# A change to a kernel

A Trainium2 kernel in raw Bass. Each change is traced through the code before it is run; then its result is given, and at the end why.

## The inputs

From the reference program:

~~~python
kernel_name = 'mk_macaron_d1_jaxref_r4_5a853a'
_drawn_inputs = setup_inputs
def setup_inputs(seed: int=0):
    np.random.seed(seed)
    _w = jnp.asarray
    def _L0_attn_setup():
        import jax, jax.numpy as jnp
        import numpy as np
        B, S, D, H = (2, 512, 256, 16)
        HD = D // H
        key = jax.random.key(seed)
        ks = jax.random.split(key, 5)
        return {'x': jax.random.normal(ks[0], (B, S, D), dtype=jnp.float32), 'qkv_w': jax.random.normal(ks[1], (3 * D, D), dtype=jnp.float32) * (1.0 / np.sqrt(D)), 'qkv_b': jax.random.normal(ks[2], (3 * D,), dtype=jnp.float32) * 0.02, 'proj_w': jax.random.normal(ks[3], (D, D), dtype=jnp.float32) * (1.0 / np.sqrt(D)), 'proj_b': jax.random.normal(ks[4], (D,), dtype=jnp.float32) * 0.02}
    _L0_attn_in = _L0_attn_setup()
    def _L0_ffn_setup():
        import jax, jax.numpy as jnp
        import numpy as np
        TOP_K = 4
        CAP_FACTOR = 4
        def swiglu(x, w1, w2, w3):
            return jax.nn.silu(x @ w1) * (x @ w3) @ w2
        key = jax.random.key(seed)
        ks = jax.random.split(key, 8)
        B, S, D, H, E = (2, 512, 256, 128, 32)
        Hs = 2 * H
        sd = lambda *sh: 1.0 / np.sqrt(sh[-2])
        x = jax.random.normal(ks[0], (B, S, D), dtype=jnp.float32)
        Wg = jax.random.normal(ks[1], (D, E), dtype=jnp.float32) * (1.0 / np.sqrt(D))
        W1 = jax.random.normal(ks[2], (E, D, H), dtype=jnp.float32) * (1.0 / np.sqrt(D))
        W3 = jax.random.normal(ks[3], (E, D, H), dtype=jnp.float32) * (1.0 / np.sqrt(D))
        W2 = jax.random.normal(ks[4], (E, H, D), dtype=jnp.float32) * (1.0 / np.sqrt(H))
        Ws1 = jax.random.normal(ks[5], (D, Hs), dtype=jnp.float32) * (1.0 / np.sqrt(D))
        Ws3 = jax.random.normal(ks[6], (D, Hs), dtype=jnp.float32) * (1.0 / np.sqrt(D))
        Ws2 = jax.random.normal(ks[7], (Hs, D), dtype=jnp.float32) * (1.0 / np.sqrt(Hs))
        return {'x': x, 'Wg': Wg, 'W1': W1, 'W2': W2, 'W3': W3, 'Ws1': Ws1, 'Ws2': Ws2, 'Ws3': Ws3}
    _L0_ffn_in = _L0_ffn_setup()
    _d = {'L0_attn_x': _L0_attn_in['x'], 'L0_attn_qkv_w': _L0_attn_in['qkv_w'], 'L0_attn_qkv_b': _L0_attn_in['qkv_b'], 'L0_attn_proj_w': _L0_attn_in['proj_w'], 'L0_attn_proj_b': _L0_attn_in['proj_b'], 'L0_ffn_Wg': _L0_ffn_in['Wg'], 'L0_ffn_W1': _L0_ffn_in['W1'], 'L0_ffn_W2': _L0_ffn_in['W2'], 'L0_ffn_W3': _L0_ffn_in['W3'], 'L0_ffn_Ws1': _L0_ffn_in['Ws1'], 'L0_ffn_Ws2': _L0_ffn_in['Ws2'], 'L0_ffn_Ws3': _L0_ffn_in['Ws3']}
    _x0 = _d['L0_attn_x']
    _d['L0_attn_x'] = jax.random.normal(jax.random.fold_in(jax.random.key(seed), 1), (1, 4096, 256), dtype=_x0.dtype)
    del _x0
    return _d
def setup_inputs(seed=0):
    import zlib
    import numpy as np
    out = dict(_drawn_inputs(seed))
    spreads = {}
    factors = {'L0_attn_proj_b': 3.162}
    for name, (base, spread) in spreads.items():
        noise = np.random.default_rng([zlib.crc32(name.encode()), seed]).standard_normal(out[name].shape)
        drawn = base * np.exp(spread * noise) if base else spread * noise
        out[name] = jnp.asarray(drawn.astype(out[name].dtype))
    for name, factor in factors.items():
        out[name] = (out[name] * factor).astype(out[name].dtype)
    return out
~~~

## The kernel

This version passes the check below. Parts that the changes do not touch are left out, as marked.

~~~python
import numpy as np
import concourse.bass as bass
from concourse import mybir
from contextlib import ExitStack
F32 = mybir.dt.float32
BF16 = mybir.dt.bfloat16
F16 = mybir.dt.float16
I32 = mybir.dt.int32
ACT = mybir.ActivationFunctionType
ALU = mybir.AluOpType
AX = mybir.AxisListType.X
P = 128
T = 4096
D = 256
DC = D // P
NT = T // P
E = 32
H = 128
HS = 256
HSC = HS // P
TOPK = 4
CAP = 4 * T * TOPK // E
NJ = T * TOPK // P + E
NW = (NJ - 4) // 4
# ... lines 25 to 27 left out
BLK = 512
NB = T // BLK
TPB = BLK // P
NH = 16
HD = D // NH
SCALE = HD ** -0.5
NPART = 2
NSHIFT = 3
# ... lines 36 to 38 left out
STEP0 = 1024.0
# ... lines 40 to 50 left out
    def sem(name):
        if name not in made:
            made[name] = nc.alloc_semaphore(f"{stage}_{name}")
        return made[name]
# ... lines 55 to 57 left out
        self.eng, self.sem, self.n, self.base = eng, sem, 0, 0
# ... lines 59 to 70 left out
        chain.base = chain.base + i * each
# ... lines 72 to 74 left out
        c.base = 0
# ... lines 76 to 96 left out
def build(nc, a, out):
    ctx = ExitStack()
    with ctx:
        sem = semaphores(nc, "k", None)
        def sb(name, shape, dt, c=ctx):
            return c.enter_context(nc.sbuf_tensor(name, shape, dt))
# ... lines 103 to 111 left out
        WE = sb("WE", [P, E, WCOLS], F32)
        RA = sb("RA", [P, NT * D], F32)
        RB = sb("RB", [P, NT * D], F32)
        X = RA[:, :].rearrange("p (t d) -> p t d", t=NT)
        XNT = RB[:, :].rearrange("p (b c q) -> p b c q", b=NB, c=DC)
        spare = WE[:, :, :].rearrange("p e w -> p (e w)")
        V = spare[:, 0:NT * D].rearrange("p (t d) -> p t d", t=NT)
        ops = spare[:, NT * D:2 * NT * D].bitcast(F16).rearrange("p (n t) -> p n t", n=4)
        hd_early = ops[:, 0:2, :].rearrange("p n t -> p (n t)").bitcast(F32).rearrange("p (b c q) -> p b c q", b=EARLY, c=DC)
        hd_in = [sem(f"hd{b}") for b in range(NB)]
        spare = spare[:, 2 * NT * D:]
        series_room = spare[:, 0:T // 2]
        norms = series_room[0:NH, :].bitcast(BF16)
        pwt = spare[:, T // 2:T // 2 + DC * D].rearrange("p (c d) -> p c d", c=DC)
        out_bias = spare[:, T // 2 + DC * D:T // 2 + (DC + 1) * D]
        spare = spare[:, T // 2 + (DC + 1) * D:]
        ident = sb("ident", [P, P], F32)
        with nc.Block() as block:
# ... lines 130 to 137 left out
            def _(pool):
                pool.memset(ident[:, :], 0.0).then_inc(sem("ident0"), 1)
                pool.wait_ge(sem("ident0"), 1)
                pool.affine_select(out=ident[:, :], in_=ident[:, :], compare_op=ALU.not_equal, fill=1.0,
                                   base=0, pattern=[[-1, P]], channel_multiplier=1).then_inc(sem("ident0"), 1)
# ... lines 143 to 151 left out
def ffn(nc, a, L, env):
    sb, pb = env["sb"], env["pb"]
    X, XNT, WE, ident = env["X"], env["XNT"], env["WE"], env["ident"]
    xn_d, pair_d = env["xn_d"], env["pair_d"]
    with ExitStack() as keep:
        sem = semaphores(nc, f"f{L}", keep)
# ... lines 158 to 162 left out
        ws2 = room[:, 2 * DC * HS:].rearrange("p (c d) -> p c d", c=HSC)
# ... lines 164 to 177 left out
def route(nc, a, L, sem, sb, pb, X, XNT, WE, env, ident, xn_d, slot_token, tile_expert, pair_slot,
          A2, TW, slot8, room):
    U = 4
# ... lines 181 to 184 left out
    hd, hd_early, hd_in, pwt, head_d = XNT, env["hd_early"], env["hd_in"], env["pwt"], env["head_d"]
    with ExitStack() as c:
# ... lines 187 to 201 left out
        base = sb(f"base{L}", [P, E], F32, c)
# ... lines 203 to 251 left out
        with nc.Block() as block:
# ... lines 253 to 270 left out
                sp.wait_ge(env["sem"]("gap_row"), 16)
            @block.gpsimd
            def _(pool):
                own = Chain(pool, sem("pool"))
# ... lines 275 to 289 left out
                pool.affine_select(out=earlier[:, :], in_=earlier[:, :], compare_op=ALU.is_gt, fill=0.0,
                                   base=0, pattern=[[1, P]], channel_multiplier=-1).then_inc(sem("consts"), 1)
                pool.affine_select(out=upto[:, 0:E], in_=upto[:, 0:E], compare_op=ALU.is_ge, fill=0.0,
                                   base=0, pattern=[[1, E]], channel_multiplier=-1).then_inc(sem("consts"), 1)
                pool.affine_select(out=upto[:, E:2 * E], in_=upto[:, E:2 * E], compare_op=ALU.is_gt, fill=0.0,
                                   base=0, pattern=[[1, E]], channel_multiplier=-1).then_inc(sem("consts"), 1)
# ... lines 296 to 428 left out
            def _(v):
                own = Chain(v, sem("dve"))
# ... lines 431 to 436 left out
                        v.wait_ge(env["sem"](f"x_in{t // TPB}"), 16)
# ... lines 438 to 544 left out
def experts(nc, a, L, sem, sb, pb, WE, ident, xn_d, pair_d, slot_token, tile_expert,
            slot_key, slot_weight, slot8, pair_weight, ws1, ws3, ws2, env):
    U = 4
    gathered = [env["sem"](f"gathered{u}") for u in range(U)]
    with ExitStack() as c:
# ... lines 550 to 553 left out
        gate = sb(f"gate{L}", [P, 2, P], F32, c)
        hid = sb(f"hid{L}", [P, U, P], F32, c)
# ... lines 556 to 561 left out
        with nc.Block() as block:
# ... lines 563 to 578 left out
            def _(pe):
# ... lines 580 to 589 left out
                def up(j):
                    pe.wait_ge(sem("chosen"), j + 1)
                    pe.wait_ge(sem("xgt_ready"), j + 1)
                    if j >= 2:
                        pe.wait_ge(sem("hid_ready"), j - 1)
                    for n in range(2):
                        for c in range(DC):
                            last = pe.matmul(psH[j % 2][:, n * P:(n + 1) * P], chosen[:, j % 2, c, n, :],
                                             xgt[:, j % 2, c * P:(c + 1) * P], start=(c == 0), stop=(c == DC - 1))
                    last.then_inc(sem("up"), 1)
# ... lines 600 to 617 left out
            def _(v):
# ... lines 619 to 640 left out
                        v.wait_ge(sem("up"), j - 1)
# ... lines 642 to 646 left out
                        v.wait_ge(sem("up"), j - 1)
                    v.tensor_copy(xgt[:, j % 2, :], psX[j % 2][:, :]).then_inc(sem("xgt_ready"), 1)
                def hidden(j):
                    v.wait_ge(sem("gated"), j + 1)
                    if j >= U:
                        v.wait_ge(sem("down"), j - U + 1)
                    v.tensor_tensor(hid[:, j % U, :], gate[:, j % 2, :], psH[j % 2][:, P:], ALU.mult)\
                     .then_inc(sem("hid_ready"), 1)
# ... lines 655 to 664 left out
            def _(act):
                for u in range(U):
                    act.sem_inc(sem(f"stored{u}"), 16)
                def step(j, s, lap):
                    if has(j, 1, NJ):
                        act.wait_ge(sem("up"), j + 2)
                        if has(j, -1, NJ):
                            act.wait_ge(sem("hid_ready"), j)
                        act.activation(gate[:, (s + 1) % 2, :], psH[(s + 1) % 2][:, 0:P], ACT.Silu).then_inc(sem("gated"), 1)
                    if has(j, -1, NJ):
                        act.wait_ge(sem("down"), j)
                        act.wait_ge(sem(f"stored{(s - 1) % U}"), lap(-1) * 16 + 16)
                        act.activation(ob[:, (s - 1) % U, :], psO[(s - 1) % 2][:, :], ACT.Copy).then_inc(sem("ob_ready"), 1)
                skewed(act, NJ, U, step)
            @block.sync
            def _(sp):
                sp.dma_start(ws1, a["Ws1"].rearrange("(c p) h -> p c h", p=P)).then_inc(sem("ws"), 16)
                sp.dma_start(ws3, a["Ws3"].rearrange("(c p) h -> p c h", p=P)).then_inc(sem("ws"), 16)
                sp.dma_start(ws2, a["Ws2"].rearrange("(c p) d -> p c d", p=P)).then_inc(sem("ws"), 16)
# ... lines 684 to 690 left out
def combine(nc, a, L, sem, sb, pb, X, XNT, pair_d, pair_slot, pair_weight, ws1, ws3, ws2, env):
    out = env["out"]
    AHEAD = 12
    FIRST = 3
    YS = AHEAD * TOPK
    y_in = [env["sem"](f"rows_in{s}") for s in range(AHEAD)]
    with ExitStack() as c:
        near = sb(f"Y{L}", [P, 4 * TOPK, D], F32, c)
        wide = env["WE"][:, :, :].rearrange("p e w -> p (e w)")
        hid = wide[:, 0:NB * HSC * BLK].rearrange("p (b m q) -> p b m q", b=NB, m=HSC)
# ... lines 701 to 706 left out
        psB = [pb(f"psB{i}_{L}", [P, BLK], F32, c) for i in range(HSC)]
        psZ = [pb(f"psZ{i}_{L}", [P, D], F32, c) for i in range(TPB)]
        def adding(s):
            return [t for t in range(NT) if t + max(6 - t // TPB, 0) == s]
        with nc.Block() as block:
# ... lines 712 to 718 left out
            def _(pool):
                pool.sem_inc(sem("y_used"), YS)
                for t in range(NT):
                    pool.wait_ge(sem("y_used"), (t + 1) * TOPK)
                    carried(pool, sem("seen_pool"))
                    for k in range(TOPK):
                        s = t % AHEAD * TOPK + k
                        pool.indirect_dma_start(row(s), None, pair_d,
                                                bass.IndirectOffsetOnAxis(ap=pair_slot[:, t, k:k + 1], axis=0))\
                            .then_inc(y_in[t % AHEAD], 16)
            @block.tensor
            def _(pe):
                def up(b, piece):
                    m, right = piece // 2, piece % 2
                    if b >= 1:
                        pe.wait_ge(sem(("s_gate", "s_side")[right]), (b - 1) * HSC + (m + 1))
                    ps, w = ((psA, ws1), (psB, ws3))[right]
                    for c in range(DC):
                        last = pe.matmul(ps[m][:, :], w[:, c, m * P:(m + 1) * P], XNT[:, b, c, :],
                                         start=(c == 0), stop=(c == DC - 1))
                    last.then_inc(sem("s_up"), 1)
                def down(t):
                    b, u = t // TPB, t % TPB
                    if u == 0:
                        pe.wait_ge(sem("s_hid"), (b + 1) * HSC)
# ... lines 744 to 758 left out
            def _(act):
                def half(b, m):
                    act.wait_ge(sem("s_up"), b * 2 * HSC + 2 * m + 1)
                    act.activation(hid[:, b, m, :], psA[m][:, :], ACT.Silu).then_inc(sem("s_gate"), 1)
                    act.wait_ge(sem("s_up"), b * 2 * HSC + 2 * m + 2)
                    act.activation(side[:, b, m, :], psB[m][:, :], ACT.Copy).then_inc(sem("s_side"), 1)
                for b in range(FIRST):
                    for m in range(HSC):
                        half(b, m)
                for b in range(NB):
                    for u in range(TPB):
                        t = b * TPB + u
                        act.wait_ge(sem("z_ready"), t + 1)
                        if u == 0:
                            act.wait_ge(sem("s_hid"), (b + 1) * HSC)
                        act.activation(Z[:, t, :], psZ[u][:, :], ACT.Copy, scale=0.5).then_inc(sem("z_kept"), 1)
                        if u % 2 == 1 and b + FIRST < NB:
                            half(b + FIRST, u // 2)
            @block.vector
            def _(v):
                def hidden(b):
                    for m in range(HSC):
                        v.wait_ge(sem("s_gate"), b * HSC + (m + 1))
                        v.wait_ge(sem("s_side"), b * HSC + (m + 1))
                        v.tensor_tensor(hid[:, b, m, :], hid[:, b, m, :], side[:, b, m, :], ALU.mult).then_inc(sem("s_hid"), 1)
                def gathered(t, k):
                    s = t % AHEAD * TOPK + k
                    v.wait_ge(y_in[t % AHEAD], 16 * TOPK * (t // AHEAD + 1))
                    v.scalar_tensor_tensor(X[:, t, :], row(s), pair_weight[:, t, k:k + 1],
                                           X[:, t, :], ALU.mult, ALU.add).then_inc(sem("y_used"), 1)
                    v.wait_ge(sem("y_used"), t * TOPK + k + (YS + 1))
                def shared(t):
                    v.wait_ge(sem("z_kept"), t + 1)
                    v.tensor_tensor(X[:, t, :], Z[:, t, :], X[:, t, :], ALU.add).then_inc(sem("z_added"), 1)
                for s in range(NT):
                    for k in range(TOPK):
                        gathered(s, k)
                    if s % 3 == 2 and s // 3 < NB:
                        hidden(s // 3)
                    for t in adding(s):
                        shared(t)
def attention(nc, a, env):
    sem, sb, pb = env["heads_sem"], env["sb"], env["pb"]
    X, V, ops, spare, ident = env["X"], env["V"], env["ops"], env["spare"], env["ident"]
    part_d, shift_d, head_d = env["part_d"], env["shift_d"], env["head_d"]
    Q, K = [ops[:, 2 * r, :] for r in range(2)], [ops[:, 2 * r + 1, :] for r in range(2)]
    exact_shift(nc, sem, sb, pb, ident, env["safe"], part_d, shift_d, Q[0])
    attend(nc, sem, sb, pb, Q, K, V, X, env["RB"], env["series_room"], spare, env["out_bias"], part_d, shift_d, head_d,
           env["hd_early"], env["hd_in"])
def balance_weights(v, link, raw, bias, square_sum, span, expo_i, expo_f, power, scaled):
    HB = 2 * D // P // 2
    link(v.tensor_tensor(span[:, :], bias[:, :], bias[:, :], ALU.mult))
    link(v.scalar_tensor_tensor(span[:, :], square_sum[:, :], float(D), span[:, :], ALU.mult, ALU.add))
    link(v.tensor_scalar(expo_i[:, :], span[:, :].bitcast(I32), 23, None, ALU.arith_shift_right))
    link(v.tensor_copy(expo_f[:, :], expo_i[:, :]))
    link(v.scalar_tensor_tensor(expo_f[:, 0:HB], expo_f[:, HB:], 2.0, expo_f[:, 0:HB], ALU.add, ALU.subtract))
    link(v.tensor_copy(expo_i[:, 0:HB], expo_f[:, 0:HB]))
    link(v.tensor_scalar(expo_i[:, 0:HB], expo_i[:, 0:HB], 2, None, ALU.arith_shift_right))
    link(v.tensor_copy(expo_f[:, 0:HB], expo_i[:, 0:HB]))
    link(v.tensor_scalar(expo_f[:, 0:HB], expo_f[:, 0:HB], 60.0, -60.0, ALU.min, ALU.max))
    link(v.tensor_scalar(power[:, 0:HB], expo_f[:, 0:HB], 2.0 ** 23, 127.0 * 2 ** 23, ALU.mult, ALU.add))
    link(v.tensor_scalar(power[:, HB:], expo_f[:, 0:HB], -2.0 ** 23, 127.0 * 2 ** 23, ALU.mult, ALU.add))
    link(v.tensor_tensor(bias[:, :], bias[:, :], power[:, :].bitcast(F32), ALU.mult))
    for b in range(2 * HB):
        v.tensor_scalar(raw[:, b, :], raw[:, b, :], power[:, b:b + 1].bitcast(F32), None, ALU.mult).then_inc(scaled, 1)
def combine_project(nc, a, f_sem, sb, pb, X, XNT, pair_d, pair_slot, pair_weight, ws1, ws3, ws2, ident, env):
    AHEAD = 4
    YS = AHEAD * TOPK
    NE = 2 * D // P
    NQ, NW = 3 * D // P, 4 * D // P
    ORDER = (6, 7, 4, 5, 0, 1, 2, 3)
    QB = 3
    LAG = TPB + 3
    SLOTS = NT + LAG + 1
    y_in = [env["sem"](f"y_in{s}") for s in range(YS)]
    sem = env["heads_sem"]
    V, ops, spare, norms = env["V"], env["ops"], env["spare"], env["norms"]
    Q, K = [ops[:, 2 * r, :] for r in range(2)], [ops[:, 2 * r + 1, :] for r in range(2)]
    steps = norms[0:NSHIFT, 0:BLK].bitcast(F16)
    LOADED = {NB // 2 - 1: slice(0, T // 2), NB - 2: slice(T // 2, T - BLK), NB - 1: slice(T - BLK, T)}
    pwt, out_bias = env["pwt"], env["out_bias"]
    query_norm, key_norm, key_mean, safe = env["query_norm"], env["key_norm"], env["key_mean"], env["safe"]
# ... lines 841 to 847 stand in the diff
    def output(b, i):
        return b * (NE + 2) + i
    with ExitStack() as c:
# ... lines 851 to 866 stand in the diff
        expo_i = sb("expo_i", [P, NE], I32, c)
        expo_f = sb("expo_f", [P, NE], F32, c)
        power = sb("power", [P, NE], I32, c)
        bias = sb("bias", [P, NE], F32, c)
        vbias = sb("vbias", [P, DC], F32, c)
        heads = sb("heads", [P, 2, NH], BF16, c)
        zero = sb("zero_shift", [NH, BLK], F16, c)
        key_sum = sb("key_sum", [P, 2, NB], F32, c)
        mean_f = sb("mean_f", [P, 2], F32, c)
        mean_sq = sb("mean_sq", [P, 2], BF16, c)
# ... lines 877 to 883 stand in the diff
        psT = pb("psTa", [P, 2, DC, P], F32, c)
        psQ = [pb(f"psQ{i}", [P, BLK], F32, c) for i in range(QB)]
        psV = pb("psV", [P, D], F32, c)
        with nc.Block() as block:
            @block.sync
            def _(sp):
                sp.dma_start(raw[:, 0:NQ, :], a["qkv_w"].rearrange("(b p) d -> p b d", p=P)).then_inc(sem("raw"), 16)
                sp.dma_start(raw[:, NQ:, :], a["proj_w"].rearrange("(b p) d -> p b d", p=P)).then_inc(sem("raw"), 16)
                sp.dma_start(bias[:, :], a["qkv_b"][0:2 * D].rearrange("(b p) -> p b", p=P),
                             allow_slow_non_contiguous=True).then_inc(sem("bias"), 16)
                sp.dma_start(vbias[:, :], a["qkv_b"][2 * D:3 * D].rearrange("(c p) -> p c", p=P),
                             allow_slow_non_contiguous=True).then_inc(sem("vbias"), 16)
                sp.dma_start(out_bias[:, :], a["proj_b"].partition_broadcast(P)).then_inc(sem("pbias"), 16)
                sp.wait_ge(sem("steps"), 2)
                for r in range(2):
                    for n in range(2):
                        at = n * HALF_ROWS + SHIFT_ROW
                        sp.dma_start(K[r][at:at + NSHIFT, :].rearrange("s (b t) -> s b t", t=BLK),
                                     steps.unsqueeze(1).to_broadcast([NSHIFT, NB, BLK])).then_inc(sem("steps_out"), 16)
                sp.wait_ge(sem("zeroed"), 1)
                for n in (0, 2):
                    sp.dma_start(shift_d[n].rearrange("h (b t) -> h b t", t=BLK),
                                 zero[:, :].unsqueeze(1).to_broadcast([NH, NB, BLK])).then_inc(sem("zeros_out"), 16)
                    for h in range(2):
                        sp.dma_start(Q[0][h * HALF_ROWS + SHIFT_ROW + n:h * HALF_ROWS + SHIFT_ROW + n + 1, :]
                                     .rearrange("h (b t) -> h b t", t=BLK),
                                     zero[0:1, :].unsqueeze(1).to_broadcast([1, NB, BLK])).then_inc(sem("zeros_out"), 16)
                for b in range(NB):
                    w = slice(b * BLK, (b + 1) * BLK)
                    for e in range(NE):
                        sp.wait_ge(sem("split"), b * NE + (e + 1))
# ... lines 915 to 918 left out
                            sp.wait_ge(sem(f"part_stored{e}"), 16 * (b + 1))
                        load_parts(sp, Q[0], K[0], part_d, 0, sem("first_ops"), LOADED[b])
                sp.wait_ge(sem("first_ops"), 16 * 12 * len(LOADED))
                for e in range(NE):
                    sp.wait_ge(sem(f"part_stored{e}"), 16 * NB)
                sp.wait_ge(sem("zeros_out"), 16 * 6)
# ... lines 925 to 943 stand in the diff
                        s = t % AHEAD * TOPK + k
# ... lines 945 to 953 stand in the diff
                    m, side = piece // 2, piece % 2
                    if side == 0 and b * HSC + m >= 1:
                        pe.wait_ge(f_sem("s_gate"), b * HSC + m)
                    if side == 1 and b * HSC + m >= 1:
                        pe.wait_ge(f_sem("s_hid"), b * HSC + m)
                    ps, w = ((psA, ws1), (psB, ws3))[side]
                    for c in range(DC):
                        last = pe.matmul(ps[:, :], w[:, c, m * P:(m + 1) * P], XNT[:, b, c, :],
                                         start=(c == 0), stop=(c == DC - 1))
                    last.then_inc(f_sem("s_up"), 1)
                def down(t):
                    b, u = t // TPB, t % TPB
                    if u == 0:
                        pe.wait_ge(f_sem("s_hid"), (b + 1) * HSC)
# ... lines 968 to 974 stand in the diff
                    pe.wait_ge(sem("xn_ready"), b * TPB + 2 * pair + 2)
                    if 2 * b + pair >= 1:
                        pe.wait_ge(sem("xnt_ready"), 2 * b + pair)
                    for u in range(2):
                        for c in range(DC):
                            last = pe.transpose(psT[:, u, c, :], xn[:, 2 * pair + u, c * P:(c + 1) * P], ident[:, :])
                    last.then_inc(sem("turned"), 1)
                def value(b, u):
# ... lines 983 to 986 left out
                    for c in range(DC):
                        last = pe.matmul(psV[:, :], xnt[:, c, u * P:(u + 1) * P], wt[:, c, 2 * D:],
                                         start=(c == 0), stop=(c == DC - 1))
                    last.then_inc(sem("v_in"), 1)
                def bank(b, i):
# ... lines 992 to 994 left out
                    return psQ[n % QB]
                def query_key(b, e):
                    ps = bank(b, e)
                    pe.wait_ge(sem("xnt_ready"), 2 * b + 2)
                    for c in range(DC):
                        last = pe.matmul(ps[:, :], wt[:, c, e * P:(e + 1) * P], xnt[:, c, :],
# ... lines 1001 to 1006 stand in the diff
                        for i in range(2):
# ... lines 1008 to 1043 stand in the diff
                    if following is not None and following[1] == 0:
                        turn(following[0], 0)
                pe.wait_ge(sem("mean_sq"), 1)
                for b in range(2):
                    last = pe.matmul(psV[0:NH, 0:1], heads[:, b, :], mean_sq[:, b:b + 1], start=(b == 0), stop=(b == 1))
                last.then_inc(sem("mean_in"), 1)
                pe.wait_ge(sem("worst"), 1)
                pe.transpose(psV[0:1, 0:NH], worst[:, :], ident[0:NH, 0:NH]).then_inc(sem("worst_row"), 1)
            @block.scalar
            def _(act):
                def gated(b, m):
                    act.wait_ge(f_sem("s_up"), b * 2 * HSC + 2 * m + 1)
                    if b * HSC + m >= 1:
                        act.wait_ge(f_sem("s_hid"), b * HSC + m)
                    act.activation(gate[:, :], psA[:, :], ACT.Silu).then_inc(f_sem("s_gate"), 1)
                def turned(b, pair):
                    act.wait_ge(sem("turned"), 2 * b + pair + 1)
                    if b >= 1 and pair == 0:
                        act.wait_ge(sem("q_in"), b * NE)
                        act.wait_ge(sem("v_in"), b * TPB)
                    act.activation(xnt[:, :, 2 * pair * P:2 * (pair + 1) * P].rearrange("p c (u t) -> p u c t", u=2),
                                   psT[:, :, :, :], ACT.Copy).then_inc(sem("xnt_ready"), 1)
                def split(b, e):
                    n = output(b, e)
                    act.wait_ge(sem("q_in"), b * NE + e + 1)
                    if b >= 1:
                        act.wait_ge(sem(f"part_stored{e}"), 16 * b)
                        act.wait_ge(sem("measured"), 2 * (b - 1) + e // 2 + 1)
                    total = key_sum[:, e - 2, b:b + 1] if e >= 2 else None
                    act.activation(parts[:, e, 0, :], psQ[n % QB][:, :], ACT.Identity, bias=bias[:, e:e + 1],
                                   accum_out=total).then_inc(sem("high"), 1)
# ... lines 1075 to 1091 stand in the diff
                        b = s // TPB - 1
                        act.wait_ge(sem("var"), b + 1)
                        act.activation(dev[:, b * TPB:(b + 1) * TPB], var[:, b * TPB:(b + 1) * TPB], ACT.Sqrt).then_inc(sem("dev"), 1)
                    if now is not None and now[1] == 0:
                        turned(now[0], 1)
                    if past is not None and past[1] == 0:
                        b = past[0]
                        act.wait_ge(sem("norm_out"), 2 * b + 1)
                        if b == 0:
# ... lines 1101 to 1108 stand in the diff
                        act.activation(V[:, b * TPB + i, :], psV[:, :], ACT.Copy).then_inc(sem("v_out"), 1)
                        split(b, i)
                        squared(b, i)
                    following = projecting(s + 1)
                    if following is not None and following[1] == 0:
                        turned(following[0], 0)
                def shifted(half):
                    w = slice(half * WIDE, (half + 1) * WIDE)
                    act.activation(shift[:, w], norms[:, w], ACT.Sqrt, scale=far[:, :]).then_inc(sem("shifts"), 1)
                    act.wait_ge(sem("shifts"), half + 1)
                    act.dma_start(shift_d[1][:, w], shift[:, w]).then_inc(sem("shift_out"), 16)
                    for h in range(2):
                        at = h * HALF_ROWS + SHIFT_ROW + 1
                        act.dma_start(Q[0][at:at + 1, w], shift[h:h + 1, w]).then_inc(sem("shift_out"), 16)
                act.wait_ge(sem("norm_kept"), NB)
                act.wait_ge(f_sem("z_ready"), NT)
# ... lines 1125 to 1127 left out
                act.activation(most[:, :], long[:, :], ACT.Sqrt, scale=far[:, :]).then_inc(sem("bounded"), 1)
                act.activation(below[:, :], low[:, :], ACT.Sqrt).then_inc(sem("bounded"), 1)
                shifted(1)
            @block.vector
            def _(v):
                own = Chain(v, sem("dve"))
# ... lines 1134 to 1140 stand in the diff
                        v.wait_ge(y_in[s], t // TPB * 16 + 16)
                        v.scalar_tensor_tensor(X[:, t, :], Y[:, s, :], pair_weight[:, t, k:k + 1],
                                               X[:, t, :], ALU.mult, ALU.add).then_inc(f_sem("y_used"), 1)
                        v.wait_ge(f_sem("y_used"), t * TOPK + k + (YS + 1))
                def shared(t):
                    v.wait_ge(f_sem("z_ready"), t + 1)
                    v.scalar_tensor_tensor(X[:, t, :], psZ[:, :], 0.5, X[:, t, :], ALU.mult, ALU.add)\
                     .then_inc(f_sem("z_added"), 1)
                    v.wait_ge(f_sem("z_added"), t + 1)
# ... lines 1150 to 1164 left out
                def split(b, e):
                    n = output(b, e)
                    v.wait_ge(sem("high"), b * NE + (e + 1))
                    v.scalar_tensor_tensor(parts[:, e, 1, :], psQ[n % QB][:, :], bias[:, e:e + 1], parts[:, e, 0, :],
                                           ALU.add, ALU.subtract).then_inc(sem("split"), 1)
                    v.wait_ge(sem("split"), b * NE + (e + 1))
                    v.sem_inc(sem("q_out"), 1)
                def longest(b):
                    for n, kept in enumerate((query_norm, key_norm)):
                        v.wait_ge(sem("measured"), 2 * b + n + 1)
                        v.tensor_reduce(kept[:, b:b + 1], psQ[output(b, NE + n) % QB][0:NH, :], AX, ALU.max)\
                         .then_inc(sem("norm_out"), 1)
# ... lines 1177 to 1200 stand in the diff
                        v.tensor_scalar(var[:, w], mv[:, w, 1], EPS, None, ALU.add).then_inc(sem("var"), 1)
                    if s % TPB == 0 and 1 <= s // TPB <= NB:
                        normalised(s // TPB - 1)
                    if past is not None and past[1] == 0:
                        longest(past[0])
                    if now is not None:
                        split(*now)
                own.link(v.tensor_reduce(far[:, :], key_norm[:, :], AX, ALU.max))
                v.tensor_scalar(far[:, :], far[:, :], 1.1 / 4, None, ALU.mult).then_inc(sem("far"), 1)
                own.link(v.tensor_reduce(mean_f[:, :], key_sum[:, :, :], AX, ALU.add))
                own.link(v.tensor_scalar(mean_f[:, :], mean_f[:, :], 1.0 / T, None, ALU.mult))
                v.tensor_tensor(mean_sq[:, :], mean_f[:, :], mean_f[:, :], ALU.mult).then_inc(sem("mean_sq"), 1)
                v.wait_ge(sem("mean_in"), 1)
                own.mark(v.tensor_reduce(long[:, :], query_norm[:, :], AX, ALU.max))
                own.link(v.tensor_copy(key_mean[:, :], psV[0:NH, 0:1]))
                v.tensor_scalar(low[:, :], long[:, :], key_mean[:, :], 1.1, ALU.mult, ALU.mult).then_inc(sem("far"), 1)
                v.wait_ge(sem("bounded"), 2)
                v.tensor_tensor(worst[:, :], most[:, :], below[:, :], ALU.add).then_inc(sem("worst"), 1)
                v.wait_ge(sem("worst_row"), 1)
                own.link(v.tensor_reduce(worst1[:, :], psV[0:1, 0:NH], AX, ALU.max))
                own.link(v.tensor_scalar(safe[:, :], worst1[:, :], LIMIT, None, ALU.is_le))
def head_parts(sp, dst, base, part_d, first, order, signal, tokens=slice(0, T)):
    for row, part in zip((0, HD, LAST_ROW), order):
        sp.dma_start(dst[base + row:base + row + HD, tokens], part_d[part, bass.ds(first, HD), tokens]).then_inc(signal, 16)
def load_parts(sp, Qr, Kr, part_d, pair, signal, tokens=slice(0, T)):
    for n in range(2):
        h = pair * 2 + n
        head_parts(sp, Qr, n * HALF_ROWS, part_d, h * HD, (0, 1, 0), signal, tokens)
        head_parts(sp, Kr, n * HALF_ROWS, part_d, h * HD + D, (0, 0, 1), signal, tokens)
# ... lines 1230 to 1234 left out
def exact_shift(nc, sem, sb, pb, ident, safe, part_d, shift_d, first_q):
    HALF = T // 2
    with ExitStack() as c:
        ops = sb("exact_ops", [P, 2, T], F16, c)
# ... lines 1239 to 1242 left out
        parts = sb("most_parts", [NT, NSHIFT, P], F16, c)
        psS = [pb(f"psSx{i}", [P, HALF], F32, c) for i in range(2)]
        with nc.Block() as block:
            @block.sync
            def _(sp):
                ok = sp.value_load(safe[0:1, 0:1], min_val=0, max_val=1)
                with sp.If(ok < 1):
                    with sp.Fori(0, NH) as h:
                        sp.wait_ge(sem("x_free"), h + 1)
                        carried(sp, sem("x_seen_sp"))
                        head_parts(sp, ops[:, 0, :], 0, part_d, h * HD, (0, 1, 0), sem("x_ops"))
                        head_parts(sp, ops[:, 1, :], 0, part_d, h * HD + D, (0, 0, 1), sem("x_ops"))
# ... lines 1255 to 1263 left out
            def _(pe):
                ok = pe.value_load(safe[0:1, 0:1], min_val=0, max_val=1)
                with pe.If(ok < 1):
                    pe.wait_ge(sem("x_blank"), 2)
                    pe.sem_inc(sem("x_free"), 1)
                    with pe.Fori(0, NH) as h:
# ... lines 1270 to 1281 left out
                        pe.transpose(psS[0][0:NT, 0:P], most[:, :], ident[:, :]).then_inc(sem("x_turned"), 1)
                        pe.sem_inc(sem("x_free"), 1)
            @block.vector
            def _(v):
                ok = v.value_load(safe[0:1, 0:1], min_val=0, max_val=1)
                with v.If(ok < 1):
                    for n in range(2):
                        v.memset(ops[SHIFT_ROW:LAST_ROW, n, :], 0.0).then_inc(sem("x_blank"), 1)
                    v.sem_inc(sem("x_read"), 2)
                    with v.Fori(0, NH) as h:
# ... lines 1292 to 1301 left out
                        v.tensor_scalar(parts[:, 0, :], high[:, :], 1.0 / STEP0, None, ALU.mult).then_inc(sem("x_copied"), 1)
# ... lines 1303 to 1310 left out
def attend(nc, sem, sb, pb, Q, K, V, X, RB, series_room, room, out_bias, part_d, shift_d,
# ... lines 1312 to 1316 left out
    HALF = 2 * BLK
# ... lines 1318 to 1324 left out
    LAG = 2
# ... lines 1326 to 1331 left out
    FIRST_DIVERTS = (4, 6, 8, 10)
# ... lines 1333 to 1346 left out
    def diverts(g):
        now = [(slot, g, d) for d, slot in enumerate(FIRST_DIVERTS)] if g == 0 else []
# ... lines 1349 to 1355 left out
    with ExitStack() as c:
# ... lines 1357 to 1363 left out
        square = [room[:, k * HALF:(k + 1) * HALF] for k in range(2)]
# ... lines 1365 to 1367 left out
        with nc.Block() as block:
            @block.gpsimd
            def _(pool):
# ... lines 1371 to 1374 left out
                def bias(b):
# ... lines 1376 to 1415 left out
            def _(pe):
# ... lines 1417 to 1469 left out
                for g in range(GROUPS):
                    at = diverts(g)
                    own = [(weigh_slot(g, n), kt) for n, kt in enumerate(order(g))]
# ... lines 1473 to 1498 left out
            def _(v):
                def fill(pair):
# ... lines 1501 to 1610 left out
~~~

## The check

Each version is built for the chip and then run in the instruction-level simulator with its race detector on. The run must end, and the outputs must be finite and agree with the reference within bounds. A version can fail by a data race, a semaphore race, a deadlock, NaN or inf, wrong values, a read of memory that it has not written, or a refusal by the build. The simulator fills memory that was never written with NaN and refuses most reads of bytes that still belong to an earlier tile.

## Change 1, to the kernel above

~~~diff
--- before.py
+++ after.py
@@ -841,7 +841,16 @@
     WIDE = T // 2
     part_d, shift_d = env["part_d"], env["shift_d"]
     Y = spare[:, 0:YS * D].rearrange("p (s d) -> p s d", d=D)
-    pause = spare[:, YS * D:YS * D + P]
+    FIRST, TWICE = 2 * HSC, LAG
+    UPS = 2 * HSC * NB
+    BALANCE_SLOT, TURN_SLOT, FOLD_SLOT = 0, 2, 3
+    def rising(s):
+        done = FIRST + 2 * TWICE
+        if s < TWICE:
+            pieces = range(FIRST + 2 * s, FIRST + 2 * s + 2)
+        else:
+            pieces = [n for n in range(done, UPS) if TWICE + (n - done) * 3 // 2 == s]
+        return [(n // (2 * HSC), n % (2 * HSC)) for n in pieces]
     def projecting(s):
         b, i = (s - LAG) // TPB, (s - LAG) % TPB
         return (b, i) if 0 <= b < NB else None
@@ -851,16 +860,16 @@
         raw = sb("raw", [P, NW, D], F32, c)
         wt = sb("wt", [P, DC, 3 * D], F32, c)
         gate = sb("sgate0", [P, BLK], F32, c)
-        hid = sb("shid0", [P, 2, HSC, BLK], F32, c)
+        hid = sb("shid0", [P, AHEAD, HSC, BLK], F32, c)
         stats = sb("astats", [P, NT, 6], F32, c)
         mv = sb("amv", [P, NT, 2], F32, c)
         var = sb("avar", [P, NT], F32, c)
         dev = sb("adev", [P, NT], F32, c)
         rstd = sb("arstd", [P, NT], F32, c)
         xn = sb("axn", [P, TPB, D], F32, c)
-        xnt = sb("axnt", [P, DC, BLK], F32, c)
+        xnt = ops[:, 2, 0:2 * DC * BLK].bitcast(F32).rearrange("p (c q) -> p c q", c=DC)
         parts = raw[:, :, :].rearrange("p b d -> p (b d)").bitcast(F16).rearrange("p (e n t) -> p e n t", e=NE, n=NPART)
-        square = sb("square", [P, NE, BLK], BF16, c)
+        square = ops[:, 2, 2 * DC * BLK:].bitcast(BF16).rearrange("p (e q) -> p e q", e=NE)
         raw_sq, vwide = xn[:, 0, :], xn[:, 1, :].rearrange("p (c q) -> p c q", c=DC)
         square_sum = sb("square_sum", [P, NE], F32, c)
         span = sb("span", [P, NE], F32, c)
@@ -877,7 +886,7 @@
         far, most, long, low, below, worst = [sb(f"bound_{name}", [NH, 1], F32, c)
                                               for name in ("far", "most", "long", "low", "below", "worst")]
         worst1 = sb("bound_worst1", [1, 1], F32, c)
-        shift = hid[0:NH, :, :, :].rearrange("p a m q -> p (a m q)").bitcast(F16)
+        shift = hid[0:NH, 0:2, :, :].rearrange("p a m q -> p (a m q)").bitcast(F16)
         psA = pb("psA0", [P, BLK], F32, c)
         psB = pb("psB0", [P, BLK], F32, c)
         psZ = pb("psZ0", [P, D], F32, c)
@@ -925,19 +934,22 @@
                 sp.wait_ge(sem("shift_out"), 16 * 6)
             @block.gpsimd
             def _(pool):
-                pool.memset(steps, -1.0).then_inc(sem("steps"), 1)
-                pool.wait_ge(sem("steps"), 1)
-                pool.memset(steps[0:1, :], -STEP0).then_inc(sem("steps"), 1)
-                pool.memset(heads[:, :, :], 1.0).then_inc(sem("heads"), 1)
-                pool.wait_ge(sem("heads"), 1)
-                pool.affine_select(out=heads[:, :, :], in_=heads[:, :, :], compare_op=ALU.is_ge, fill=0.0,
-                                   base=0, pattern=[[P, 2], [-HD, NH]], channel_multiplier=1).then_inc(sem("heads"), 1)
-                pool.wait_ge(sem("heads"), 2)
-                pool.affine_select(out=heads[:, :, :], in_=heads[:, :, :], compare_op=ALU.is_ge, fill=0.0,
-                                   base=HD - 1, pattern=[[-P, 2], [HD, NH]], channel_multiplier=-1).then_inc(sem("heads"), 1)
-                pool.memset(zero[:, :], 0.0).then_inc(sem("zeroed"), 1)
+                def constants():
+                    pool.memset(steps, -1.0).then_inc(sem("steps"), 1)
+                    pool.wait_ge(sem("steps"), 1)
+                    pool.memset(steps[0:1, :], -STEP0).then_inc(sem("steps"), 1)
+                    pool.memset(heads[:, :, :], 1.0).then_inc(sem("heads"), 1)
+                    pool.wait_ge(sem("heads"), 1)
+                    pool.affine_select(out=heads[:, :, :], in_=heads[:, :, :], compare_op=ALU.is_ge, fill=0.0,
+                                       base=0, pattern=[[P, 2], [-HD, NH]], channel_multiplier=1).then_inc(sem("heads"), 1)
+                    pool.wait_ge(sem("heads"), 2)
+                    pool.affine_select(out=heads[:, :, :], in_=heads[:, :, :], compare_op=ALU.is_ge, fill=0.0,
+                                       base=HD - 1, pattern=[[-P, 2], [HD, NH]], channel_multiplier=-1).then_inc(sem("heads"), 1)
+                    pool.memset(zero[:, :], 0.0).then_inc(sem("zeroed"), 1)
                 pool.sem_inc(f_sem("y_used"), YS)
                 for t in range(NT):
+                    if t == AHEAD:
+                        constants()
                     pool.wait_ge(f_sem("y_used"), (t + 1) * TOPK)
                     carried(pool, f_sem("seen_pool"))
                     for k in range(TOPK):
@@ -945,9 +957,6 @@
                         pool.indirect_dma_start(Y[:, s, :], None, pair_d,
                                                 bass.IndirectOffsetOnAxis(ap=pair_slot[:, t, k:k + 1], axis=0))\
                             .then_inc(y_in[s], 16)
-                        if t * TOPK + k >= 1:
-                            pool.wait_ge(f_sem("paused"), t * TOPK + k)
-                        pool.memset(pause[:, 0:P], 0.0).then_inc(f_sem("paused"), 1)
             @block.tensor
             def _(pe):
                 def up(b, piece):
@@ -968,7 +977,7 @@
                     if t >= 1:
                         pe.wait_ge(f_sem("z_added"), t)
                     for m in range(HSC):
-                        last = pe.matmul(psZ[:, :], hid[:, b % 2, m, u * P:(u + 1) * P], ws2[:, m, :],
+                        last = pe.matmul(psZ[:, :], hid[:, b % AHEAD, m, u * P:(u + 1) * P], ws2[:, m, :],
                                          start=(m == 0), stop=(m == HSC - 1))
                     last.then_inc(f_sem("z_ready"), 1)
                 def turn(b, pair):
@@ -1001,6 +1010,8 @@
                                          start=(c == 0), stop=(c == DC - 1))
                     last.then_inc(sem("q_in"), 1)
                 def measure(b):
+                    if b == 0:
+                        pe.wait_ge(sem("heads"), 3)
                     for n in range(2):
                         ps = bank(b, NE + n)
                         pe.wait_ge(sem("squared"), b * NE + 2 * n + 2)
@@ -1008,36 +1019,42 @@
                             last = pe.matmul(ps[0:NH, :], heads[:, i, :], square[:, 2 * n + i, :],
                                              start=(i == 0), stop=(i == 1))
                         last.then_inc(sem("measured"), 1)
+                def turn_weights():
+                    pe.wait_ge(sem("raw"), 32)
+                    for n, b in enumerate(ORDER):
+                        if b < NE:
+                            pe.wait_ge(sem("w_scaled"), b + 1)
+                        if n >= 2:
+                            pe.wait_ge(sem("w_out"), n - 1)
+                        for c in range(DC):
+                            last = pe.transpose(psQ[n % 2][:, c * P:(c + 1) * P], raw[:, b, c * P:(c + 1) * P], ident[:, :])
+                        last.then_inc(sem("w_turned"), 1)
+                def fold_bias():
+                    pe.wait_ge(sem("w_out"), NW)
+                    pe.wait_ge(sem("vwide"), 1)
+                    for c in range(DC):
+                        last = pe.matmul(psV[:, :], vwide[:, c, :], pwt[:, c, :], start=(c == 0), stop=(c == DC - 1))
+                    last.then_inc(sem("vb_in"), 1)
                 pe.wait_ge(f_sem("ws"), 48)
-                for piece in range(2 * HSC):
+                for piece in range(FIRST):
                     up(0, piece)
-                pe.wait_ge(sem("raw"), 32)
-                for n, b in enumerate(ORDER):
-                    if b < NE:
-                        pe.wait_ge(sem("w_scaled"), b + 1)
-                    if n >= 2:
-                        pe.wait_ge(sem("w_out"), n - 1)
-                    for c in range(DC):
-                        last = pe.transpose(psQ[n % 2][:, c * P:(c + 1) * P], raw[:, b, c * P:(c + 1) * P], ident[:, :])
-                    last.then_inc(sem("w_turned"), 1)
-                pe.wait_ge(sem("w_out"), NW)
-                pe.wait_ge(sem("vwide"), 1)
-                for c in range(DC):
-                    last = pe.matmul(psV[:, :], vwide[:, c, :], pwt[:, c, :], start=(c == 0), stop=(c == DC - 1))
-                last.then_inc(sem("vb_in"), 1)
-                pe.wait_ge(sem("out_bias"), 1)
-                pe.wait_ge(sem("heads"), 3)
                 for s in range(SLOTS):
                     now, past = projecting(s), projecting(s - TPB)
-                    if s // TPB + 1 < NB:
-                        up(s // TPB + 1, s % TPB)
+                    for b, piece in rising(s):
+                        up(b, piece)
                     if s < NT:
                         down(s)
+                    if s == TURN_SLOT:
+                        turn_weights()
+                    if s == FOLD_SLOT:
+                        fold_bias()
                     if now is not None and now[1] == 0:
                         turn(now[0], 1)
                     if past is not None and past[1] == 0:
                         measure(past[0])
                     if now is not None:
+                        if now == (0, 0):
+                            pe.wait_ge(sem("out_bias"), 1)
                         value(*now)
                         query_key(*now)
                     following = projecting(s + 1)
@@ -1075,17 +1092,19 @@
                 def squared(b, e):
                     act.wait_ge(sem("high"), b * NE + e + 1)
                     act.activation(square[:, e, :], parts[:, e, 0, :], ACT.Square).then_inc(sem("squared"), 1)
-                act.wait_ge(sem("raw"), 32)
-                for e in range(NE):
-                    act.activation(raw_sq, raw[:, e, :], ACT.Square, accum_out=square_sum[:, e:e + 1])\
-                       .then_inc(sem("w_squared"), 1)
-                    act.wait_ge(sem("w_squared"), e + 1)
                 for m in range(HSC):
                     gated(0, m)
-                for n, b in enumerate(ORDER):
-                    act.wait_ge(sem("w_turned"), n + 1)
-                    dst = wt[:, :, b * P:(b + 1) * P] if b < NQ else pwt[:, :, (b - NQ) * P:(b - NQ + 1) * P]
-                    act.activation(dst, psQ[n % 2][:, 0:D].rearrange("p (c q) -> p c q", c=DC), ACT.Copy).then_inc(sem("w_out"), 1)
+                def weight_squares():
+                    act.wait_ge(sem("raw"), 32)
+                    for e in range(NE):
+                        act.activation(raw_sq, raw[:, e, :], ACT.Square, accum_out=square_sum[:, e:e + 1])\
+                           .then_inc(sem("w_squared"), 1)
+                        act.wait_ge(sem("w_squared"), e + 1)
+                def turned_weights():
+                    for n, b in enumerate(ORDER):
+                        act.wait_ge(sem("w_turned"), n + 1)
+                        dst = wt[:, :, b * P:(b + 1) * P] if b < NQ else pwt[:, :, (b - NQ) * P:(b - NQ + 1) * P]
+                        act.activation(dst, psQ[n % 2][:, 0:D].rearrange("p (c q) -> p c q", c=DC), ACT.Copy).then_inc(sem("w_out"), 1)
                 for s in range(SLOTS):
                     now, past = projecting(s), projecting(s - TPB)
                     if s % TPB == 0 and 1 <= s // TPB <= NB:
@@ -1101,8 +1120,13 @@
                             act.wait_ge(sem("steps_out"), 16 * 4)
                         act.activation(norms[:, b * BLK:(b + 1) * BLK], psQ[output(b, NE) % QB][0:NH, :], ACT.Copy)\
                            .then_inc(sem("norm_kept"), 1)
-                    if s // TPB + 1 < NB and s % 2 == 0:
-                        gated(s // TPB + 1, s % TPB // 2)
+                    for up_b, piece in rising(s):
+                        if piece % 2 == 0:
+                            gated(up_b, piece // 2)
+                    if s == BALANCE_SLOT:
+                        weight_squares()
+                    if s == TURN_SLOT:
+                        turned_weights()
                     if now is not None:
                         b, i = now
                         act.wait_ge(sem("v_in"), b * TPB + i + 1)
@@ -1134,7 +1158,7 @@
                 def hidden(b, m):
                     v.wait_ge(f_sem("s_gate"), b * HSC + (m + 1))
                     v.wait_ge(f_sem("s_up"), b * 2 * HSC + 2 * m + 2)
-                    v.tensor_tensor(hid[:, b % 2, m, :], gate[:, :], psB[:, :], ALU.mult).then_inc(f_sem("s_hid"), 1)
+                    v.tensor_tensor(hid[:, b % AHEAD, m, :], gate[:, :], psB[:, :], ALU.mult).then_inc(f_sem("s_hid"), 1)
                 def gathered(t):
                     for k in range(TOPK):
                         s = t % TPB * TOPK + k
@@ -1177,24 +1201,31 @@
                     v.wait_ge(sem("norm_out"), 2 * b + 2)
                     v.wait_ge(sem("norm_kept"), b + 1)
                     v.sem_inc(sem("q_out"), 2)
-                v.wait_ge(sem("bias"), 16)
-                v.wait_ge(sem("w_squared"), NE)
-                balance_weights(v, own.link, raw, bias, square_sum, span, expo_i, expo_f, power, sem("w_scaled"))
-                v.wait_ge(sem("vbias"), 16)
-                v.tensor_copy(vwide, vbias[:, :].unsqueeze(2).to_broadcast([P, DC, P])).then_inc(sem("vwide"), 1)
+                def balanced():
+                    v.wait_ge(sem("bias"), 16)
+                    v.wait_ge(sem("w_squared"), NE)
+                    balance_weights(v, own.link, raw, bias, square_sum, span, expo_i, expo_f, power, sem("w_scaled"))
+                    v.wait_ge(sem("vbias"), 16)
+                    v.tensor_copy(vwide, vbias[:, :].unsqueeze(2).to_broadcast([P, DC, P])).then_inc(sem("vwide"), 1)
+                def folded():
+                    v.wait_ge(sem("pbias"), 16)
+                    v.wait_ge(sem("vb_in"), 1)
+                    v.tensor_tensor(out_bias[:, :], psV[:, :], out_bias[:, :], ALU.add).then_inc(sem("out_bias"), 1)
                 for m in range(HSC):
                     hidden(0, m)
-                v.wait_ge(sem("pbias"), 16)
-                v.wait_ge(sem("vb_in"), 1)
-                v.tensor_tensor(out_bias[:, :], psV[:, :], out_bias[:, :], ALU.add).then_inc(sem("out_bias"), 1)
                 for s in range(SLOTS):
                     now, past = projecting(s), projecting(s - TPB)
                     if s < NT:
                         gathered(s)
-                        if s % 2 == 1 and s // TPB + 1 < NB:
-                            hidden(s // TPB + 1, s % TPB // 2)
+                        for up_b, piece in rising(s):
+                            if piece % 2 == 1:
+                                hidden(up_b, piece // 2)
                         shared(s)
                         measured(s)
+                    if s == BALANCE_SLOT:
+                        balanced()
+                    if s == FOLD_SLOT:
+                        folded()
                     if s < NT and s % TPB == TPB - 1:
                         w = slice(s - TPB + 1, s + 1)
                         v.wait_ge(sem("aggregated"), s + 1)
~~~

### Trace

**Step 1: the hunks.**
1. Drops `pause`; adds `FIRST`, `TWICE`, `UPS`, three slot constants and `rising(s)`.
2. `hid` ring goes from 2 to `AHEAD` (4) blocks; `xnt` and `square` move into `ops[:, 2, ...]`.
3. `shift` aliases `hid[0:NH, 0:2]`.
4. Pool: constants are issued at `t == AHEAD`; the `paused` memset and wait go.
5. PE: `down` uses `b % AHEAD`; the `heads` wait moves into `measure(0)`; weight turning goes to slot 2, the bias fold to slot 3, the `out_bias` wait to `now == (0, 0)`; `up` follows `rising`.
6. ACT: weight squares at slot 0, weight copies at slot 2, `gated` follows `rising`.
7. DVE: `hidden` uses `b % AHEAD`; `balanced` at slot 0, `folded` at slot 3.

**Step 2: the list of `rising`.** HSC=2, TPB=4, so LAG=7, FIRST=4, TWICE=7, UPS=32, done=18, SLOTS=40. Slots 0..6 give pieces (4,5), (6,7), ..., (16,17). Later, `7 + (n-18)*3//2` gives 18→7, 19→8, 20→10, 21→11, 22→13, 23→14, 24→16, 25→17, 26→19, 27→20, 28→22, 29→23, 30→25, 31→26. Every piece from 4 to 31 appears once, in order, and all are below slot 32, so the vector's `if s < NT` guard drops none. PE takes all, ACT the even ones, DVE the odd ones.

**Step 3: can the up/gate/hidden ring lock?** Let g = b*2+m. Side 0 waits `s_gate` ≥ g, side 1 waits `s_hid` ≥ g; `gated` waits `s_up` ≥ 2g+1 and `s_hid` ≥ g; `hidden` waits `s_gate` ≥ g+1 and `s_up` ≥ 2g+2. Before the loop: pieces 0..3 run against `gated(0,0/1)` and `hidden(0,0/1)`, which now precede weight work on both engines. Slot 0: piece 4 needs `s_gate` 2 and piece 5 `s_hid` 2, both from the prologue. ACT's `gated(1,0)` comes before `weight_squares`, DVE's `hidden(1,0)` before `shared(0)` and `balanced`. Slot 7: piece 18 (g=9) needs `s_gate` 9, issued by ACT in slot 6. Slot 8: piece 19 needs `s_hid` 9, made by DVE in slot 6; `hidden` g=9 needs the gate of slot 7. Last: piece 31 at slot 26 needs `s_hid` 15, made in slot 23. Each wait looks to an earlier slot or to a prior instruction of the same slot.

**Step 4: is `hid` ready for `down`, and free for rewriting?** `down(4)` needs `s_hid` 4: g=2,3 in slots 0,1. `down(16)` needs 10: g=9 in slot 8. `down(20)`: g=11 in slot 14. `down(24)`: g=13 in slot 20. `down(28)`: g=15 in slot 26. All precede their use.
Rewriting: block 4 overwrites block 0 at slot 6 (piece 17). No explicit wait on `z_ready` stands in `hidden`. But `shared(5)` ran earlier on DVE with `v.wait_ge(f_sem("z_ready"), t + 1)`, so downs 0..5 have completed, while block 0 needs only 0..3. Block 5 at slot 11 needs down 7; block 6 at slot 17 needs 11; block 7 at slot 23 needs 15. The `z_ready` wait covers each.

**Step 5: weight path, slots 0 to 3.** ACT slot 0 waits `raw` 32, squares into `xn[:, 0, :]` and increments `w_squared`. DVE slot 0 `balanced` waits `w_squared` NE, scales `raw` and writes `vwide` = `xn[:, 1, :]`. PE slot 2, after `down(2)`, waits `w_scaled` b+1 and `w_out` n-1 and alternates `psQ[0]`, `psQ[1]`. ACT slot 2 copies after its `gated(2,0)`, so PE's piece 10 in slot 3, needing `s_gate` 5, is not held behind the copies in a cycle. PE slot 3 fold waits `w_out` 8 and `vwide` 1; DVE slot 3 `folded` waits `vb_in` after `shared(3)`, which PE has served before the fold. No cycle.

Does `normalised(0)` overwrite `vwide` or `raw_sq` too early? It runs on DVE at slot 4, after `v.wait_ge(sem("vb_in"), 1)` in slot 3 and `w_squared` in slot 0. Both aliases are closed. Its body is left out, but it is called at that place.

**Step 6: PSUM and aliases at slot 7.** `psV`: written by the fold, read by `folded`, rewritten by `value(0,0)`, which follows `pe.wait_ge(sem("out_bias"), 1)`. `psQ[0]`: PE waited for `w_out` NW at slot 3, so ACT's copies are finished. `wt` is complete by the same wait. `parts` lies on `raw`: ACT's first `split` at slot 7 comes after its own wait for the eighth `w_turned`, so the transposes have read `raw`, and those waited for every `w_scaled`. Ordered.

**Step 7: who else touches `ops[:, 2]`?** That is `Q[1]`. `xnt` takes F16 columns 0..2047, that is 1024 F32 = 2×512; `square` takes 2048..4095 as BF16 = 4×512. They do not overlap. In this block SP writes `K[r]` (ops 1 and 3), zeros into `Q[0]` (ops 0), and `load_parts(sp, Q[0], K[0], ...)`. No printed line writes `Q[1]` here; V, Y, `norms`, `pwt` and `out_bias` are other ranges of `spare`. `Q[1]` is wanted only in `attend`, in later blocks. Lines 915 to 918 are left out, but the printed call names `Q[0]`.
First writes: ACT writes each half of `xnt` before PE waits `xnt_ready`; ACT writes `square` before PE waits `squared`. Rewrites keep the `q_in`, `v_in` and `measured` waits. Operands are SBUF, starting at multiples of their element size, with dtypes as before; a double bitcast of `ops` already serves `hd_early`.
Space: `hid` adds 2*2*512*4 = 8192 bytes; `xnt` frees 4096 and `square` 4096. The total is unchanged.

**Step 8: `shift` and the tail.** `hid[0:NH, 0:2]` holds 2048 F32 = 4096 F16 = T, contiguous. ACT writes it only after `act.wait_ge(f_sem("z_ready"), NT)`, so every `down` is finished and the DVE writes before them too.

**Step 9: Pool.** Does losing `paused` lose an order? The memset touched only its own scratch. Slot reuse rests on `y_used` ≥ (t+1)*4 with 16 preset, and each slot has its own `y_in[s]`, so no completion counts mix. `carried` is left out. The constants are issued before t=4's wait and depend only on Pool's own increments. Their consumers: SP waits `steps` 2 and `zeroed` 1, `measure(0)` waits `heads` 3 at slot 11, and ACT overwrites `steps` inside `norms` only after `steps_out` 64. SP blocked meanwhile has already issued all weight and bias loads, so slots 0 to 3 are fed. `steps` reaches 2 independently of the projection, so `part_stored` follows.

**Step 10: busy later slots.** Slot 11: ACT waits `norm_out`, needing DVE's `longest(0)`, which follows `hidden` g=10 (gate from slot 10, piece 21 from PE slot 11) and PE's `measure(0)`. Slot 19: ACT waits for `norm_out` before `gated` g=13; neither PE nor DVE needs that gate before slot 20. Slot 16: ACT waits `var` 4, made by DVE in slot 15. No circular wait.

**Step 11: weighing.** No fault is found. The riskiest new access is the `hid[:, b % AHEAD, ...]` rewrite running up to several blocks ahead, closed by `shared`'s `z_ready` wait; next is `xnt` on `Q[1]`, closed by the absence of any `Q[1]` write among the printed lines and by the block end. Residual risk sits in the left-out bodies. The forecast is a pass.

Verdict before the run: it passes the check (chance of passing: 88 in 100).

### Result

The version passed the check. It also gave the right result on a Trainium2 chip.

## Why change 1 passed

A near version deadlocked:

~~~text
DeadlockException: Deadlock detected!
simulate(): machine quiescent with 48 timeline(s) still parked — deadlock:
  core 0 I-10263: parked on SemWait { wait: SyncWait { sync_type: semaphore, id: 216, ant_name: Some("f0_s_gate"), wait_mode: sem_ge_imm, wait_value: Some(3), wait_reg: None }, receive_overhead_ns: 11 }
  core 0 I-8604: parked on SemWait { wait: SyncWait { sync_type: semaphore, id: 205, ant_name: Some("a_split"), wait_mode: sem_ge_imm, wait_value: Some(1), wait_reg: None }, receive_overhead_ns: 0 }
[cut]
~~~

From that version to this one:

~~~diff
--- before.py
+++ after.py
@@ -1095,13 +1095,15 @@
                 for m in range(HSC):
                     gated(0, m)
-                act.wait_ge(sem("raw"), 32)
-                for e in range(NE):
-                    act.activation(raw_sq, raw[:, e, :], ACT.Square, accum_out=square_sum[:, e:e + 1])\
-                       .then_inc(sem("w_squared"), 1)
-                    act.wait_ge(sem("w_squared"), e + 1)
-                for n, b in enumerate(ORDER):
-                    act.wait_ge(sem("w_turned"), n + 1)
-                    dst = wt[:, :, b * P:(b + 1) * P] if b < NQ else pwt[:, :, (b - NQ) * P:(b - NQ + 1) * P]
-                    act.activation(dst, psQ[n % 2][:, 0:D].rearrange("p (c q) -> p c q", c=DC), ACT.Copy).then_inc(sem("w_out"), 1)
+                def weight_squares():
+                    act.wait_ge(sem("raw"), 32)
+                    for e in range(NE):
+                        act.activation(raw_sq, raw[:, e, :], ACT.Square, accum_out=square_sum[:, e:e + 1])\
+                           .then_inc(sem("w_squared"), 1)
+                        act.wait_ge(sem("w_squared"), e + 1)
+                def turned_weights():
+                    for n, b in enumerate(ORDER):
+                        act.wait_ge(sem("w_turned"), n + 1)
+                        dst = wt[:, :, b * P:(b + 1) * P] if b < NQ else pwt[:, :, (b - NQ) * P:(b - NQ + 1) * P]
+                        act.activation(dst, psQ[n % 2][:, 0:D].rearrange("p (c q) -> p c q", c=DC), ACT.Copy).then_inc(sem("w_out"), 1)
                 for s in range(SLOTS):
                     now, past = projecting(s), projecting(s - TPB)
@@ -1122,4 +1124,8 @@
                         if piece % 2 == 0:
                             gated(up_b, piece // 2)
+                    if s == BALANCE_SLOT:
+                        weight_squares()
+                    if s == TURN_SLOT:
+                        turned_weights()
                     if now is not None:
                         b, i = now
~~~

The order on ACT was the easiest thing to break. PE turns weights only at `TURN_SLOT` (2), after the slot 0 and 1 pieces. In slot 1, piece 6 (block 1, m=1) waits for `s_gate` 3. The third gate is `gated(1, 0)` in ACT's slot 0. The vector engine's `hidden(1, 0)` in slot 0 also waits for 3, ahead of `balanced()`.

The near version let ACT wait for `w_turned` before its slot loop. ACT then needs PE's slot 2, while PE and the vector engine need ACT's slot 0: a cycle. The message fits: I-10263 is parked on `f0_s_gate` at 3, though it names no engine, so it is likely PE or the vector engine. I-8604, on `a_split` at 1, is likely SP, a downstream victim.

Here `if s == TURN_SLOT: turned_weights()` stands after slot 2's `gated`, so gates 3, 4 and 5 are issued before ACT waits for `w_turned`. `weight_squares()` after slot 0's `gated` needs only the `raw` load and its own increments. The rule comes from the code: each engine meets its queued waits in order. The message is consistent with it.

The trace in hindsight. The forecast was right. Step 3 placed `gated(1,0)` before `weight_squares`, and step 5 placed the copies after `gated(2,0)`; together they rule out the near version's cycle. Step 11 ranked the `hid` rewrite as riskiest; its `z_ready` closure holds, but the near version shows ACT's order to be the more fragile place. Step 5 rested partly on the unprinted body of `normalised`, step 7 on lines left out around `load_parts`, and step 9 on `carried`; the passing run settles those for the simulator, and the chip's right result agrees.

To carry over. When work from a prologue moves into numbered slots on one engine, place each partner engine's waits for it in the matching slot, after the increments the first engine needs to reach that slot.
